# Macaron MoE kernel: even early-block count for the second expert pass, and merging one token tile per batch on the PE through diagonal gate matrices

A Trainium2 kernel in Tile, reviewed for correctness before it was run.

## The reference

~~~python
import numpy as np
import jax
import jax.numpy as jnp
def _softmax(x, axis=-1):
    return jax.nn.softmax(x, axis=axis)
def _gelu(x):
    return jax.nn.gelu(x, approximate=True)
def _silu(x):
    return jax.nn.silu(x)
def _sigmoid(x):
    return jax.nn.sigmoid(x)
def _layernorm(x, axis=-1, eps=1e-05):
    m = jnp.mean(x, axis=axis, keepdims=True)
    v = jnp.var(x, axis=axis, keepdims=True)
    return (x - m) / jnp.sqrt(v + eps)
def _scatter_add(tgt, idx, src, axis=0):
    return tgt.at[idx].add(src)
def _segment_sum(src, seg, n):
    return jax.ops.segment_sum(src, seg, n)
kernel_name = 'mk_macaron_d1_jaxref_r8_2745a8'
def setup_inputs(seed: int=0):
    np.random.seed(seed)
    _w = jnp.asarray
    def _L0_attn_setup():
        import jax, jax.numpy as jnp
        import numpy as np
        import math
        HIDDEN = 256
        NUM_HEADS = 16
        HEAD_SIZE = HIDDEN // NUM_HEADS
        BATCH = 2
        SEQ = 256
        key = jax.random.key(seed)
        k_x, k_wq, k_bq, k_wo, k_bo = jax.random.split(key, 5)
        scale_in = 1.0 / math.sqrt(HIDDEN)
        return {'x': jax.random.normal(k_x, (BATCH, SEQ, HIDDEN), dtype=jnp.float32), 'Wqkv': jax.random.normal(k_wq, (HIDDEN, 3 * HIDDEN), dtype=jnp.float32) * scale_in, 'bqkv': jax.random.normal(k_bq, (3 * HIDDEN,), dtype=jnp.float32) * 0.01, 'Wo': jax.random.normal(k_wo, (HIDDEN, HIDDEN), dtype=jnp.float32) * scale_in, 'bo': jax.random.normal(k_bo, (HIDDEN,), dtype=jnp.float32) * 0.01}
    _L0_attn_in = _L0_attn_setup()
    def _L0_ffn_setup():
        import jax, jax.numpy as jnp
        import numpy as np
        HIDDEN = 256
        N_EXPERTS = 8
        N_SHARED = 2
        TOP_K = 2
        MOE_FF = 176
        SHARED_FF = N_SHARED * MOE_FF
        SCALE = 2.5
        BATCH, SEQ = (2, 128)
        key = jax.random.key(seed)
        ks = jax.random.split(key, 8)
        s = 0.02
        return {'hidden_states': jax.random.normal(ks[0], (BATCH, SEQ, HIDDEN), jnp.float32), 'gate_w': jax.random.normal(ks[1], (N_EXPERTS, HIDDEN), jnp.float32) * s, 'shared_wg': jax.random.normal(ks[2], (SHARED_FF, HIDDEN), jnp.float32) * s, 'shared_wu': jax.random.normal(ks[3], (SHARED_FF, HIDDEN), jnp.float32) * s, 'shared_wd': jax.random.normal(ks[4], (HIDDEN, SHARED_FF), jnp.float32) * s, 'exp_wg': jax.random.normal(ks[5], (N_EXPERTS, MOE_FF, HIDDEN), jnp.float32) * s, 'exp_wu': jax.random.normal(ks[6], (N_EXPERTS, MOE_FF, HIDDEN), jnp.float32) * s, 'exp_wd': jax.random.normal(ks[7], (N_EXPERTS, HIDDEN, MOE_FF), jnp.float32) * s}
    _L0_ffn_in = _L0_ffn_setup()
    _d = {'L0_attn_x': _L0_attn_in['x'], 'L0_attn_Wqkv': _L0_attn_in['Wqkv'], 'L0_attn_bqkv': _L0_attn_in['bqkv'], 'L0_attn_Wo': _L0_attn_in['Wo'], 'L0_attn_bo': _L0_attn_in['bo'], 'L0_ffn_gate_w': _L0_ffn_in['gate_w'], 'L0_ffn_shared_wg': _L0_ffn_in['shared_wg'], 'L0_ffn_shared_wu': _L0_ffn_in['shared_wu'], 'L0_ffn_shared_wd': _L0_ffn_in['shared_wd'], 'L0_ffn_exp_wg': _L0_ffn_in['exp_wg'], 'L0_ffn_exp_wu': _L0_ffn_in['exp_wu'], 'L0_ffn_exp_wd': _L0_ffn_in['exp_wd']}
    _x0 = _d['L0_attn_x']
    _d['L0_attn_x'] = jax.random.normal(jax.random.fold_in(jax.random.key(seed), 1), (4, 512, 256), dtype=_x0.dtype)
    del _x0
    return _d
def reference(L0_attn_x, L0_attn_Wqkv, L0_attn_bqkv, L0_attn_Wo, L0_attn_bo, L0_ffn_gate_w, L0_ffn_shared_wg, L0_ffn_shared_wu, L0_ffn_shared_wd, L0_ffn_exp_wg, L0_ffn_exp_wu, L0_ffn_exp_wd):
    def _L0_attn_ref(x, Wqkv, bqkv, Wo, bo):
        import jax, jax.numpy as jnp
        import numpy as np
        import math
        HIDDEN = 256
        NUM_HEADS = 16
        HEAD_SIZE = HIDDEN // NUM_HEADS
        BATCH = 2
        SEQ = 256
        b, s, _ = x.shape
        kqv = x @ Wqkv + bqkv
        kqv = kqv.reshape(b, s, 3, NUM_HEADS, HEAD_SIZE)
        q = kqv[:, :, 0]
        k = kqv[:, :, 1]
        v = kqv[:, :, 2]
        scores = jnp.einsum('bsnh,btnh->bnst', k, q) / math.sqrt(HEAD_SIZE)
        ones = jnp.ones_like(scores)
        scores = jnp.triu(scores) + -10000.0 * jnp.tril(ones, k=-1)
        attn = jax.nn.softmax(scores, axis=2)
        out = jnp.einsum('bnkq,bknh->bqnh', attn, v)
        out = out.reshape(b, s, NUM_HEADS * HEAD_SIZE)
        return out @ Wo + bo
    def _L0_ffn_ref(hidden_states, gate_w, shared_wg, shared_wu, shared_wd, exp_wg, exp_wu, exp_wd):
        import jax, jax.numpy as jnp
        import numpy as np
        HIDDEN = 256
        N_EXPERTS = 8
        N_SHARED = 2
        TOP_K = 2
        MOE_FF = 176
        SHARED_FF = N_SHARED * MOE_FF
        SCALE = 2.5
        BATCH, SEQ = (2, 128)
        B, S, D = hidden_states.shape
        T = B * S
        xf = hidden_states.reshape(T, D)
        scores = jax.nn.sigmoid(xf @ gate_w.T)
        topk_w, topk_idx = jax.lax.top_k(scores, TOP_K)
        topk_w = topk_w / (topk_w.sum(axis=-1, keepdims=True) + 1e-20)
        topk_w = topk_w * SCALE
        shared_out = jax.nn.silu(xf @ shared_wg.T) * (xf @ shared_wu.T) @ shared_wd.T
        h = jax.nn.silu(jnp.einsum('td,efd->etf', xf, exp_wg)) * jnp.einsum('td,efd->etf', xf, exp_wu)
        all_out = jnp.einsum('etf,edf->etd', h, exp_wd)
        picked = all_out[topk_idx, jnp.arange(T)[:, None]]
        routed_out = (topk_w[..., None] * picked).sum(axis=1)
        return (shared_out + routed_out).reshape(B, S, D)
    x = L0_attn_x
    x = x + 0.5 * _L0_ffn_ref(_layernorm(x, axis=-1), L0_ffn_gate_w, L0_ffn_shared_wg, L0_ffn_shared_wu, L0_ffn_shared_wd, L0_ffn_exp_wg, L0_ffn_exp_wu, L0_ffn_exp_wd)
    x = x + _L0_attn_ref(_layernorm(x, axis=-1), L0_attn_Wqkv, L0_attn_bqkv, L0_attn_Wo, L0_attn_bo)
    x = x + 0.5 * _L0_ffn_ref(_layernorm(x, axis=-1), L0_ffn_gate_w, L0_ffn_shared_wg, L0_ffn_shared_wu, L0_ffn_shared_wd, L0_ffn_exp_wg, L0_ffn_exp_wu, L0_ffn_exp_wd)
    return x
_drawn_inputs = setup_inputs
def setup_inputs(seed=0):
    import zlib
    import numpy as np
    out = dict(_drawn_inputs(seed))
    spreads = {}
    factors = {'L0_attn_bqkv': 4.878,
     'L0_attn_bo': 5.872,
     'L0_ffn_gate_w': 8.569,
     'L0_ffn_shared_wg': 2.893,
     'L0_ffn_shared_wu': 2.862,
     'L0_ffn_shared_wd': 2.857,
     'L0_ffn_exp_wg': 2.721,
     'L0_ffn_exp_wu': 2.692,
     'L0_ffn_exp_wd': 2.679}
    for name, (base, spread) in spreads.items():
        noise = np.random.default_rng([zlib.crc32(name.encode()), seed]).standard_normal(out[name].shape)
        drawn = base * np.exp(spread * noise) if base else spread * noise
        out[name] = jnp.asarray(drawn.astype(out[name].dtype))
    for name, factor in factors.items():
        out[name] = (out[name] * factor).astype(out[name].dtype)
    return out
~~~

## The kernel before

This version passed the check below.

Parts that the change does not touch are left out, as marked.

~~~python
from contextlib import ExitStack
import concourse.bass as bass
import concourse.tile as tile
from concourse import mybir
from concourse.masks import make_causal_mask, make_identity, make_lower_triangular
from concourse._compat import with_exitstack
F32 = mybir.dt.float32
I32 = mybir.dt.int32
U32 = mybir.dt.uint32
PE = mybir.EngineType.PE
SP = mybir.EngineType.SP
AF = mybir.ActivationFunctionType
ALU = mybir.AluOpType
AX = mybir.AxisListType
PSUM = bass.MemoryType.PSUM
DRAM = bass.MemoryType.DRAM
P = 128
B = 4
S = 512
D = 256
NT = S // P
KD = D // P
H = 16
HD = 16
NG = 4
NH = 2
E = 8
FE = 176
FS = 352
NC = 3
G2 = 2 * FE
FR = FE - P
HP = P // 2
T = B * S
W = D + 16
ROWS = T + P
PADROW = E * ROWS
ALL = T * 2 // P + E - 1
EARLY = ((B - 1) * S * 2 - E * (P - 1) + P - 1) // P
FIRST, LAST = range(2)
NBS = [ALL, EARLY, ALL - EARLY]
WHOLE, SOON, REST = range(3)
MIXED = (B - 1) * S * 2 // P + E - 1 - EARLY
LAYER = [FIRST, LAST, LAST]
NB = max(NBS)
EPS = 1e-5
SCALE = 2.5
MASKED = -10000.0
DROP = -1e30
BIG = 3e38
def rows_of(c):
    return min(P, FS - c * P)
@with_exitstack
def macaron(ctx: ExitStack, tc: tile.TileContext, x_in, wqkv_in, bqkv_in, wo_in, bo_in, gate_in,
            swg_in, swu_in, swd_in, egu_in, ewd_in, out):
    nc = tc.nc
    const = ctx.enter_context(tc.tile_pool(name="const", bufs=1))
    work = ctx.enter_context(tc.tile_pool(name="work", bufs=2))
    dram = ctx.enter_context(tc.tile_pool(name="dram", bufs=1, space=DRAM))
    ps = ctx.enter_context(tc.tile_pool(name="ps", bufs=2, space=PSUM))
    ctx.enter_context(tc.manual_schedule())
    def bank(name, tag, bufs=3):
        return ps.tile([P, S], F32, tag=tag, name=name, bufs=bufs)
    def dense(name):
        return bank(name, "dense", 2)
    xs = [const.tile([P, NT, D], F32, name=f"x{b}") for b in range(B)]
    def load_x(b, eng):
        eng.dma_start(out=xs[b], in_=x_in[b].rearrange("(n p) d -> p n d", p=P))
    wsg = const.tile([P, KD, FS + E], F32, name="wsg")
    gw = wsg[:, :, FS:FS + E]
    wsu = const.tile([P, KD, FS], F32, name="wsu")
    wsd = const.tile([P, NC, D], F32, name="wsd")
    wgu = const.tile([P, KD, E * G2], F32, name="wgu")
    wd = const.tile([P, 2, E * D], F32, name="wd")
    wqkv = const.tile([P, KD, 3 * D], F32, name="wqkv")
    wo = const.tile([P, KD, D], F32, name="wo")
    bv = const.tile([P, D], F32, name="bv")
    bo = const.tile([P, D], F32, name="bo")
    bqk = const.tile([P, 2, NH], F32, name="bqk")
# ... lines 80 to 99 left out
    ident = const.tile([P, P], F32, name="ident")
    make_identity(nc, ident)
    power = const.tile([P, NT], F32, name="power")
    nc.vector.memset(power, -0.5)
    desc = const.tile([P, E], F32, name="desc")
    for e in range(E):
        nc.vector.memset(desc[:, e:e + 1], float(E - e))
    triangle = const.tile([P, S], F32, name="triangle")
    nc.gpsimd.memset(triangle, 0.0)
    make_causal_mask(nc, triangle[:, S - P:S], mask_val=DROP)
    later = const.tile([P, P], F32, name="later")
    make_lower_triangular(nc, later, val=1.0, diag=False)
    ones = const.tile([P, P], F32, name="ones")
    nc.gpsimd.memset(ones, 1.0)
    nfloor = const.tile([P, NT], F32, name="nfloor")
    nc.gpsimd.memset(nfloor, -MASKED)
    nc.gpsimd.affine_select(
        out=nfloor, in_=nfloor, compare_op=ALU.not_equal, fill=BIG,
        base=-(S - 1), pattern=[[P, NT]], channel_multiplier=1,
    )
    def numbers(pool, name, pattern, base=0, channel=0):
        t = pool.tile([P] + [n for _, n in pattern], F32, name=name)
        nc.gpsimd.iota(t, pattern=pattern, base=base, channel_multiplier=channel,
                       allow_small_or_imprecise_dtypes=True)
        return t
    token = numbers(const, "token", [[P, B * NT]], channel=1)
    first_row = numbers(const, "first_row", [[0, NT], [ROWS, E]])
    filled = numbers(const, "filled", [[P, T // P]])
    base = const.tile([P, 2 * E], F32, name="base")
    change = const.tile([P, 2 * E], F32, name="change")
    nc.gpsimd.memset(change[:, 2 * E - 1:2 * E], 0.0)
    need2 = const.tile([P, 2 * E], F32, name="need2")
    block = numbers(const, "block", [[1, NB]])
    block_row = numbers(const, "block_row", [[P, NB]])
    blank = const.tile([P, W], F32, name="blank")
    nc.gpsimd.memset(blank, 0.0)
    nc.gpsimd.iota(blank[:, D:D + 1], pattern=[[0, 1]], base=T, channel_multiplier=1,
                   allow_small_or_imprecise_dtypes=True)
    nc.gpsimd.memset(blank[:, D + 1:D + 2], -1.0)
    ticked = const.tile([1, 1], F32, name="ticked")
    warm = const.tile([P, 1], F32, name="warm")
    nc.scalar.activation(warm, ones[:, 0:1], AF.Exp)
    dispatched, returned = {}, {}
    for g in (FIRST, LAST):
        dispatched[g] = dram.tile([PADROW + P, W], F32, name=f"dispatched{g}")
        returned[g] = dram.tile([2 * T, D], F32, name=f"returned{g}")
    va = const.tile([P, NT, H, 32], F32, name="va")
    spread = [const.tile([P, NT, 4, 32], F32, name=f"spread{v}") for v in range(2)]
    own = const.tile([P, 2], F32, name="own")
    extra = const.tile([P, 2], F32, name="extra")
    qscale = const.tile([P, 2], F32, name="qscale")
    qbias = const.tile([P, 2, NH], F32, name="qbias")
    kbias = const.tile([P, 2, NH], F32, name="kbias")
# ... lines 153 to 157 left out
    def constants():
        blocks = ident.rearrange("p (r c) -> p r c", c=32)
        for v in range(2):
            nc.vector.tensor_reduce(own[:, v:v + 1], blocks[:, :, 16 * v:16 * v + 16], AX.XY, ALU.add)
# ... lines 162 to 170 left out
    def measure(b, tiles=range(NT)):
        if tiles[0] == 0:
            stats[b] = work.tile([P, NT, 2], F32, tag="mv", name="mv", bufs=4)
        for t in tiles:
            st = work.tile([P, 6], F32, tag="st", name="st", bufs=4)
            nc.vector.bn_stats(st, xs[b][:, t, :])
            nc.vector.bn_aggr(stats[b][:, t, :], st)
    def root(b):
        rs = work.tile([P, NT], F32, tag="rs", name="rs", bufs=4)
# ... lines 180 to 182 left out
    def offset(b):
        shift = work.tile([P, NT], F32, tag="nmr", name="nmr", bufs=4)
        nc.vector.scalar_tensor_tensor(shift, stats[b][:, :, 0], -1.0, roots[b], ALU.mult, ALU.mult)
        shifts[b] = shift
    def scale(b, tiles=range(NT), pool=None):
        if tiles[0] == 0:
            normed[b] = (pool or work).tile([P, NT, W], F32, tag="xn", name="xn", bufs=4 if pool else 2)
        for t in tiles:
            nc.scalar.activation(
                normed[b][:, t, 0:D], xs[b][:, t, :], AF.Identity,
                bias=shifts[b][:, t:t + 1], scale=roots[b][:, t:t + 1],
            )
    def transposed(src, k, dst):
        pt = dense("pt")
        for t in range(NT):
            nc.tensor.transpose(pt[:, t * P:(t + 1) * P], src[:, t, k * P:(k + 1) * P], ident)
        nc.scalar.copy(dst[:, k, :], pt)
    rowsT, counts, gates, tops = {}, {}, {}, {}
    moves = [[], []]
    backs = [[], []]
    SYNC = mybir.DependencyInfo(mybir.DependencyClass.Sync, mybir.DependencyReason.DATA)
# ... lines 204 to 209 left out
    def after(ins, others):
        for o in others:
            tc.add_manual_dep(ins, o.name, SYNC, reason="rows written through indices")
    def small(tag, shape=(P, NT, E), pool=None):
        if pool:
            return pool.tile(list(shape), F32, tag=f"{tag}w", name=tag)
        return work.tile(list(shape), F32, tag=tag, name=tag)
    def over(v, n):
        return v.unsqueeze(2).to_broadcast([P, n, E])
    def logits(bs, b, half):
# ... lines 220 to 223 left out
        for t in (2 * half, 2 * half + 1):
            for k in range(KD):
                nc.tensor.matmul(
                    pl[:, bs.index(b) * NT + t, :],
                    lhsT=rowsT[b][:, k, t * P:(t + 1) * P], rhs=gw[:, k, :],
                    start=(k == 0), stop=(k == KD - 1),
                )
    RIDERS = (0, B - 2, B - 1)
    AT = FS - (NC - 1) * P
    riding, lent = {}, []
    def free_tile(name):
        return lent[0].tile([P, NT, D], F32, tag="at", name=name)[:, 0:2].rearrange("p t d -> p (t d)")
    def ride(b, gs):
        if b == 0:
            lT = lent[0].tile([P, 2, H, 1 + HD], F32, tag="behind", name="lT")
# ... lines 239 to 241 left out
        else:
            lT = lent[1].tile([P, S], F32, name="lT")
        riding[b] = lT
        nc.scalar.copy(lT[AT:AT + E], gs[AT:AT + E])
    def alight(b):
        pl = dense("pl")[:, 0:NT * E].rearrange("p (t e) -> p t e", e=E)
        lT = riding.pop(b)
        for t in range(NT):
            nc.tensor.transpose(pl[:, t], lT[AT:AT + E, t * P:(t + 1) * P], ident[AT:AT + E, AT:AT + E])
        tops[(b,)] = {"pl": pl}
    def sigmoid(bs, i, pool=None):
# ... lines 253 to 286 left out
    def count(group, b):
        if b == 0:
            counts[group] = const.tile([P, B * NT + 1, E], F32, name=f"counts{group}")
# ... lines 290 to 299 left out
    def rank(group, b):
# ... lines 301 to 304 left out
        both = r["both"]
        nc.tensor.matmul(pp, lhsT=later, rhs=both.rearrange("p t e -> p (t e)"), start=True, stop=False)
        nc.tensor.matmul(pp, lhsT=ones, rhs=cum.rearrange("p t e -> p (t e)"), start=False, stop=True)
        row = small("r_row")
        nc.vector.tensor_tensor(row, pp.rearrange("p (t e) -> p t e", e=E), first_row, ALU.add)
# ... lines 310 to 313 left out
        at = r["at"] = work.tile([P, 2, NT], U32, tag="r_at", name="r_at")
        nc.vector.tensor_copy(at, dest)
    def gate(group, b):
# ... lines 317 to 321 left out
        g = work.tile([P, 2, NT], F32, tag="gate", name="gate", bufs=B + 1)
        nc.vector.scalar_tensor_tensor(
            g, best, 0.5 * SCALE, rec.unsqueeze(1).to_broadcast([P, 2, NT]), ALU.mult, ALU.mult
        )
        gates[group, b] = g
    def send(group, b, i):
        t, n = i // 2, i % 2
# ... lines 329 to 334 left out
        apart(f"moved{group}", moves[group], ins)
        if group == LAST and b == B - 1:
            apart("late", [], ins)
    def value(ap, engine, top):
# ... lines 339 to 343 left out
    def plan(run, pool=None):
# ... lines 345 to 347 left out
        def small(name, shape, dt=F32, keep=False):
            if pool or keep:
                return (pool or work).tile(list(shape), dt, tag=f"p_{name}{run}", name=f"p_{name}", bufs=1)
# ... lines 351 to 354 left out
        total = dense("total")[:, 0:E]
        nc.tensor.matmul(total, lhsT=ones, rhs=counts[group][:, tiles], start=True, stop=True)
        if run != SOON:
            def padded(rows):
# ... lines 359 to 362 left out
            padded(slice(PADROW, PADROW + P))
            pads = small("pads", (P, E), I32, True)
            nc.vector.tensor_tensor(pads, total, first_row[:, 0], ALU.add)
            for e in range(E):
# ... lines 367 to 412 left out
        nc.vector.scalar_tensor_tensor(row, ex, float(ROWS), row, ALU.mult, ALU.add)
        rows_i = small("rows", (P, nb), I32, True)
        nc.vector.tensor_scalar(rows_i, row, float(PADROW), None, ALU.min)
        gu_i = small("gu", (P, nb), I32, True)
        nc.vector.tensor_scalar(gu_i, ex, E - 1.0, float(G2), ALU.min, ALU.mult)
        d_i = small("d", (P, nb), I32, True)
        nc.vector.tensor_scalar(d_i, ex, E - 1.0, float(D), ALU.min, ALU.mult)
        number = small("number", (P, nb), keep=True)
        nc.vector.tensor_scalar(number, ex, -1.0, float(E), ALU.mult, ALU.add)
        tables[run] = rows_i, gu_i, d_i, number
# ... lines 423 to 431 left out
    def experts(fp, runs, beside):
        pairs = [(r, list(range(j, min(j + 2, NBS[r])))) for r in runs for j in range(0, NBS[r], 2)]
        AHEAD = 3
        xbs, wrs, ids, xTs, hTs = {}, {}, {}, {}, {}
        hbs = [fp.tile([P, 3, P], F32, name=f"hb{i}") for i in range(2)]
        for hb in hbs:
            nc.vector.memset(hb[:, 1], 0.0)
        def load(p):
            g, js = pairs[p]
            xb = fp.tile([P, 2, W], F32, tag="xb", name="xb", bufs=5)
# ... lines 442 to 448 left out
            if len(js) > 1:
                wr = wrs[p] = fp.tile([P, D], F32, tag="wr", name="wr", bufs=AHEAD + 4)
                o = value(tables[g][2][0:1, js[1]:js[1] + 1], SP, (E - 1) * D)
                nc.sync.dma_start(out=wr[HP:HP + FR], in_=ewd_in[P:FE, bass.ds(o, D)])
        def turn_rows(p):
            g, js = pairs[p]
            xb, n, j = xbs.pop(p), len(js), js[0]
            pt = bank("xt", "b").rearrange("p (i k q) -> p i k q", i=2, k=KD)
            for i in range(n):
                for k in range(KD):
                    nc.tensor.transpose(pt[:, i, k], xb[:, i, k * P:(k + 1) * P], ident)
            xT = fp.tile([P, 2, KD, P], F32, tag="xT", name="xT", bufs=2)
            nc.scalar.copy(xT[:, 0:n], pt[:, 0:n])
            xTs[p] = xT
            second = fp.tile([P, 2], F32, tag="second", name="second", bufs=3)
# ... lines 464 to 466 left out
            to = fp.tile([P, 2], U32, tag="to", name="to", bufs=6)
# ... lines 468 to 471 left out
        def gate_up(p):
            g, js = pairs[p]
            xT, n = xTs.pop(p), len(js)
            a = fp.tile([P, 2, FE], F32, tag="ab", name="ab", bufs=2)
            hb = hbs[p % 2]
            gus = []
            for i, j in enumerate(js):
                gu = bank("gu", "a")
                gus.append(gu)
                o = value(tables[g][1][0:1, j:j + 1], PE, (E - 1) * G2)
                for k in range(KD):
                    nc.tensor.matmul(
                        gu[:, 0:G2], lhsT=xT[:, i, k], rhs=wgu[:, k, bass.ds(o, G2)],
                        start=(k == 0), stop=(k == KD - 1),
# ... lines 486 to 494 left out
        def turn_hidden(p):
            hb, n = hbs[p % 2], len(pairs[p][1])
            pt = dense("ht").rearrange("p (c q) -> p c q", q=P)
            for c in range(n + 1):
                nc.tensor.transpose(pt[:, c], hb[:, c], ident)
            hT = fp.tile([P, 3, P], F32, tag="hT", name="hT", bufs=2)
            nc.vector.tensor_copy(hT[:, 0:n + 1], pt[:, 0:n + 1])
            hTs[p] = hT
        def down(p):
            g, js = pairs[p]
            hT, n, to = hTs.pop(p), len(js), ids.pop(p)
            pys = [bank("yb", "b")[:, 0:D] for _ in js]
            os = [value(tables[g][2][0:1, j:j + 1], PE, (E - 1) * D) for j in js]
            for i, o in enumerate(os):
                nc.tensor.matmul(pys[i], lhsT=hT[:, 2 * i], rhs=wd[:, 0, bass.ds(o, D)], start=True, stop=False)
            rests = [wd[0:FR, 1, bass.ds(os[0], D)]]
            if n > 1:
                rests.append(wrs.pop(p)[HP:HP + FR])
            for i, rest in enumerate(rests):
                r = slice(i * HP, i * HP + FR)
                nc.tensor.matmul(pys[i], lhsT=hT[r, 1], rhs=rest, start=False, stop=True)
            y = fp.tile([P, 2, D], F32, tag="yb", name="yb", bufs=3)
            for i in range(n):
                (nc.vector.tensor_copy if i else nc.scalar.copy)(y[:, i], pys[i])
                tick()
                layer = LAYER[g]
                apart(f"back{layer}", backs[layer], nc.gpsimd.indirect_dma_start(
                    out=returned[layer][:], out_offset=bass.IndirectOffsetOnAxis(ap=to[:, i:i + 1], axis=0),
                    in_=y[:, i], in_offset=None, bounds_check=2 * T - 1, oob_is_err=False,
                ).ins)
                if g == REST and js[i] >= MIXED:
                    for k in range(2 * (B - 1)):
                        apart(f"others{k}", [], backs[layer][-1])
        N = len(pairs)
        for p in range(AHEAD):
            load(p)
        for s in range(N + 3):
            if s + AHEAD < N:
                load(s + AHEAD)
            for f, p in ((turn_rows, s), (gate_up, s - 1), (turn_hidden, s - 2), (down, s - 3)):
                if 0 <= p < N:
                    f(p)
            for f, *args in beside.get(s, ()):
                f(*args)
    fetched = {}
    def fetch(group, b, pool=None, both=False, parts=((0, 1), (2, 3)), ns=(0, 1)):
        if ns[0] == 0:
            fetched[group, b] = (pool or work).tile(
                [P, 2, NT, D], F32, tag="ys", name="ys", bufs=B - 1 if pool else 1
            )
        ys = fetched[group, b]
        for ts in parts:
            for n in ns:
                lo, size = n * T + b * S + ts[0] * P, len(ts) * P
                ins = (nc.scalar if both and n else nc.sync).dma_start(
                    out=ys[:, n, ts[0]:ts[-1] + 1],
                    in_=returned[group][lo:lo + size, :].rearrange("(t p) d -> p t d", p=P),
                ).ins
                if group == LAST and b < B - 1:
                    apart(f"others{2 * b + n}", [], ins)
                after(ins, backs[group])
    def merge(group, b, t):
        for n in range(2):
            nc.vector.scalar_tensor_tensor(
                xs[b][:, t], fetched[group, b][:, n, t], gates[group, b][:, n, t:t + 1], xs[b][:, t],
                ALU.mult, ALU.add,
            )
    def weighted(group, b, i):
        t, n = i // 2, i % 2
        y = fetched[group, b][:, n, t]
        nc.scalar.mul(y, y, gates[group, b][:, n, t:t + 1])
    def joined(group, b, i):
        t, n = i // 2, i % 2
        nc.gpsimd.tensor_tensor(xs[b][:, t], xs[b][:, t], fetched[group, b][:, n, t], ALU.add)
    def store(b, q, eng=None):
        (eng or nc.sync).dma_start(
            out=out[b, 2 * q * P:(2 * q + 2) * P, :].rearrange("(n p) d -> p n d", p=P),
            in_=xs[b][:, 2 * q:2 * q + 2],
        )
    hs, pending, waiting, late = {}, [], [], []
    UNITS = NC + 2
    def shared(b, i, silu, ring):
        xnT = rowsT[b]
        if i < NC:
            c, m = i, rows_of(i)
            gs = []
            def products(n):
                w = (wsg, wsu)[n]
                gs.append(bank("gs", "a"))
                rider = n == 0 and c == NC - 1 and late and b in RIDERS
                cols = m + E if rider else m
                for k in range(KD):
                    nc.tensor.matmul(
                        gs[-1][:cols], lhsT=w[:, k, c * P:c * P + cols], rhs=xnT[:, k, :],
                        start=(k == 0), stop=(k == KD - 1),
                    )
                if rider:
                    ride(b, gs[-1])
            def gated():
                h = hs[b, c] = work.tile([P, S], F32, tag="h", name="h", bufs=NC + 1)
                if silu:
                    nc.scalar.activation(h[:m], gs[0][:m], AF.Silu)
                else:
                    nc.scalar.activation(h[:m], gs[0][:m], AF.Tanh, scale=0.5)
                    nc.vector.scalar_tensor_tensor(h[:m], h[:m], 1.0, gs[0][:m], ALU.add, ALU.mult)
                nc.vector.scalar_tensor_tensor(
                    h[:m], h[:m], 1.0 if silu else 0.5, gs[1][:m], ALU.mult, ALU.mult
                )
            return products, gated
        q = i - NC
        po = (bank("po", "a") if ring else dense("po")).rearrange("p (i d) -> p i d", d=D)
        def products(i):
            t = 2 * q + i
            for c in range(NC):
                m = rows_of(c)
                nc.tensor.matmul(
                    po[:, i, :], lhsT=hs[b, c][:m, t * P:(t + 1) * P], rhs=wsd[:m, c, :],
                    start=(c == 0), stop=(c == NC - 1),
                )
        def added():
            xv = xs[b][:, 2 * q:2 * q + 2, :]
            nc.vector.scalar_tensor_tensor(xv, po, 0.5, xv, ALU.mult, ALU.add)
        return products, added
    def flush():
        while pending:
            pending.pop(0)()
    def fill(silu=True, lag=1, ring=False):
        flush()
        products, post = shared(*waiting.pop(0), silu, ring)
        for n in range(2):
            products(n)
        pending.append(post)
        if not lag:
            flush()
    def wait_in_order(units):
        late.append(units)
        waiting.extend(units)
    opened = []
    def half_fill(silu=True, ring=False):
        if not opened:
            flush()
            opened.append(shared(*waiting.pop(0), silu, ring))
            opened[0][0](0)
# ... lines 638 to 650 left out
    LEAD = 10
    PER = 2 * NT
    TILES = [0, 3, 2, 1]
    def attention(ap, beside):
# ... lines 655 to 657 left out
        def turn_in(b, k):
            if k == 0:
                xnTs[b] = work.tile([P, KD, S], F32, tag="xnT", name="xnT")
            transposed(normed[b], k, xnTs[b])
        def project(b, half, s, k):
            if k == 0:
                pqs[b] = dense("pq")
            pq, c0 = pqs[b], s * D + half * P
            nc.tensor.matmul(
                pq, lhsT=wqkv[:, k, c0:c0 + P], rhs=xnTs[b][:, k, :], start=(k == 0), stop=(k == KD - 1)
            )
# ... lines 669 to 671 left out
            to = ap.tile([P, 2, S], F32, tag=name, name=name, bufs=3)
# ... lines 673 to 679 left out
        def values(b, i, n):
# ... lines 681 to 683 left out
            for k in range(KD):
                nc.tensor.matmul(
                    pv[:, n], lhsT=xnTs[b][:, k, t * P:(t + 1) * P],
                    rhs=wqkv[:, k, 2 * D:3 * D], start=(k == 0), stop=(k == KD - 1),
# ... lines 688 to 694 left out
        def behind(b):
            bh = ap.tile([P, 2, H, 1 + HD], F32, tag="behind", name="behind")
# ... lines 697 to 700 left out
        def bias(b, q):
            xv = xs[b][:, 2 * q:2 * q + 2]
            nc.gpsimd.tensor_tensor(xv, xv, bo.unsqueeze(1).to_broadcast([P, 2, D]), ALU.add)
        def rows(r):
            return slice(32 * r, 32 * r + 32)
        def max_pair(w, pair):
            b, g, t = w // 16, w // 4 % 4, TILES[w % 4]
            half, v, n = g // 2, g % 2, (t + 1) * P
            if w % 16 == 0 and pair == 0:
                mxs[b] = ap.tile([P, NT, H], F32, tag="mx", name="mx", bufs=2)
            h = 4 * g + 2 * pair
            scs = []
            for i in range(2):
                r = rows(2 * pair + i)
                scs.append(bank("sm", "a")[:, :n])
                nc.tensor.matmul(
                    scs[i], lhsT=qs[b, half][r, v, t * P:n], rhs=ks[b, half][r, v, 0:n],
                    start=True, stop=True,
                )
            for i, sc in enumerate(scs):
# ... lines 721 to 730 left out
        def shift(j):
# ... lines 732 to 734 left out
            for t in range(NT):
                nc.tensor.transpose(pm[:, t * P:(t + 1) * P], sp[:, t].rearrange("p r c -> p (r c)"), ident)
            nc.vector.tensor_tensor(q[:, g % 2], q[:, g % 2], pm, ALU.add)
        def exp_pair(w, pair):
            b, g, c = w // 16, w // 4 % 4, w % 4
            half, v, n = g // 2, g % 2, S - c * P
            if w not in prs:
                prs[w] = ap.tile([P, 4, n], F32, tag=f"pr{c}", name=f"pr{c}", bufs=2 if c < 1 else 1)
            pr = prs[w]
            for i in (2 * pair, 2 * pair + 1):
                sc = bank("se", "b")
                nc.tensor.matmul(
                    sc[:, :n], lhsT=ks[b, half][rows(i), v, c * P:(c + 1) * P],
                    rhs=qs[b, half][rows(i), v, c * P:S], start=True, stop=True,
                )
                nc.scalar.activation(pr[:, i], sc[:, :n], AF.Exp)
            dg = pr[:, 2 * pair:2 * pair + 2, 0:P]
            nc.gpsimd.affine_select(
                out=dg, in_=dg, compare_op=ALU.is_ge, fill=0.0,
                base=0, pattern=[[0, 2], [1, P]], channel_multiplier=-1,
            )
        def weigh(j, c):
# ... lines 757 to 761 left out
            for r in range(4):
                nc.tensor.matmul(
                    av[rows(r), c * P:S], lhsT=va[:, c, 4 * g + r, :], rhs=pr[:, r],
                    start=(c == 0), stop=(c == NT - 1),
                )
            if c == NT - 1:
                if g == 0:
                    oTs[b] = ap.tile([P, NG, S], F32, tag="oT", name="oT")
                nc.scalar.copy(oTs[b][:, g, :], av)
        def masked_weight(b):
            we = ap.tile([P, NT, H], F32, tag="we", name="we", bufs=1)
# ... lines 773 to 778 left out
            os[b] = ap.tile([P, NT, H, 1 + HD], F32, tag="o", name="o")
        def masked(b, t):
            pw = dense("pw")[:, 0:H * (1 + HD)].rearrange("p (h d) -> p h d", d=1 + HD)
            nc.tensor.matmul(pw, lhsT=later, rhs=va[:, t, :, 0:1 + HD], start=True, stop=(t == NT - 1))
            if t < NT - 1:
                nc.tensor.matmul(pw, lhsT=ones, rhs=sums[b][t], start=False, stop=True)
            nc.vector.tensor_tensor(
                os[b][:, t], pw, wes[b][:, t].unsqueeze(2).to_broadcast([P, H, 1 + HD]), ALU.mult
            )
        def normalize(b, t):
            if t == 0:
                ats[b] = ap.tile([P, NT, D], F32, tag="at", name="at")
            pa = dense("pa")
            for g in range(NG):
                nc.tensor.transpose(pa[:, g * P:(g + 1) * P], oTs[b][:, g, t * P:(t + 1) * P], ident)
            o = os[b][:, t]
            nc.vector.tensor_tensor(o, o, pa.rearrange("p (h d) -> p h d", d=32)[:, :, 0:1 + HD], ALU.add)
            rc = ap.tile([P, H], F32, tag="rc", name="rc", bufs=2)
# ... lines 797 to 801 left out
        def turn(b, k):
            if k == 0:
                aTs[b] = work.tile([P, KD, S], F32, tag="fT", name="aT")
            transposed(ats[b], k, aTs[b])
        def output(b, i, n):
# ... lines 807 to 809 left out
            for k in range(KD):
                nc.tensor.matmul(
                    py[:, n], lhsT=aTs[b][:, k, t * P:(t + 1) * P], rhs=wo[:, k, :],
                    start=(k == 0), stop=(k == KD - 1),
                )
            if n == 1:
                xv = xs[b][:, 2 * i:2 * i + 2]
                nc.vector.tensor_tensor(xv, xv, py, ALU.add)
        def at_round(s, f, *args):
            beside.setdefault(s, []).append((f, args))
        NW = 16 * B
# ... lines 821 to 868 left out
        for _ in range(5):
            fill()
        for t in (0, 1):
            merge(FIRST, 0, t)
        for i in range(NT, 2 * NT):
            weighted(FIRST, 0, i)
            joined(FIRST, 0, i)
        measure(0)
        root(0)
        fill()
        offset(0)
        scale(0)
        flush()
        for k in range(KD):
            turn_in(0, k)
        fill(ring=True)
        for half in range(2):
            for s in range(2):
                if (half, s) != (1, 1):
                    for k in range(KD):
                        project(0, half, s, k)
        flush()
        for k in range(KD):
            at_round(-LEAD, project, 0, 1, 1, k)
# ... lines 893 to 901 left out
        for i in range(2, 2 * NT):
            send(LAST, b - 1, i)
        arrived.extend(moves[LAST])
        gate(LAST, b - 1)
        fill()
        fill()
        for t in range(NT):
            normalize(b, t)
        fill()
        for k in range(KD):
            turn(b, k)
        fill(lag=0)
        for n in range(2):
            output(b, 0, n)
        measure(b, (0, 1))
        fill()
        for n in range(2):
            output(b, 1, n)
        measure(b, (2, 3))
        root(b)
    def turn_out(b, k, pool=None, tag="fT"):
        if k == 0:
            rowsT[b] = (pool or work).tile([P, KD, S], F32, tag=tag, name="fT", bufs=2)
        transposed(normed[b], k, rowsT[b])
    def start(fp):
        def turned(b):
            for k in range(KD):
                turn_out(b, k, fp if b < 2 else None)
        def scored(bs):
            for b in bs:
# ... lines 932 to 945 left out
        def units(n):
            for _ in range(n):
                fill()
        wait_with(*range(B))
        measure(0)
        root(0)
        measure(1, (0, 1))
        offset(0)
        scale(0, pool=fp)
        measure(1, (2, 3))
        root(1)
        turned(0)
        offset(1)
        scale(1, pool=fp)
        measure(2)
        root(2)
# ... lines 962 to 968 left out
        for b in (2, 3):
            scale(b, pool=fp)
        blanks()
        choose((0,))
# ... lines 973 to 979 left out
        scatter(1)
        sigmoid((2, 3), 0, fp)
        units(1)
        choose((2, 3), fp)
        units(2)
        for b in (2, 3):
            scatter(b)
        units(1)
        plan(WHOLE, fp)
        units(2)
        constants()
        units(6)
        flush()
    kept = dram.tile([P, KD, S], F32, name="kept")
    def keep(b):
        nc.sync.dma_start(out=kept, in_=rowsT[b])
    def fetch_kept(b):
        rowsT[b] = work.tile([P, KD, S], F32, tag="xnT", name="kT")
        nc.sync.dma_start(out=rowsT[b], in_=kept)
    with tc.tile_pool(name="experts0", bufs=1) as fp:
        start(fp)
        experts(fp, [WHOLE], {})
    beside = {}
    def at_round(s, f, *args):
        beside.setdefault(s, []).append((f, args))
    for b in range(1, B):
        r0 = 8 * NT * b
        at_round(r0 - 44 if b > 1 else -LEAD, fetch, FIRST, b)
        for i in range(2 * NT):
            at_round(r0 - 39 + i, weighted, FIRST, b, i)
            at_round(r0 - 38 + i, joined, FIRST, b, i)
        for t in range(NT):
            at_round(r0 - 36 + 2 * t, measure, b, (t,))
# ... lines 1013 to 1016 left out
    for b in range(B - 2):
# ... lines 1018 to 1033 left out
        at_round(r0 + 75, top, (b,), 1)
        at_round(r0 + 76, count, LAST, b)
        at_round(r0 + 76, label, b)
        at_round(r0 + 77, rank, LAST, b)
        for i in range(2 * NT):
            at_round(r0 + 78 + i, send, LAST, b, i)
        at_round(r0 + 86, gate, LAST, b)
    b, r0 = B - 2, 8 * NT * (B - 2)
    for t in range(NT):
# ... lines 1043 to 1045 left out
    for i in range(2):
        at_round(r0 + 53 + i, scale, b, (2 * i, 2 * i + 1))
        at_round(r0 + 55, turn_out, b, i)
        at_round(r0 + 59 + i, sigmoid, (b,), i)
        at_round(r0 + 63, send, LAST, b, i)
    for n in range(2):
        at_round(r0 + 60 + n, top, (b,), n)
    at_round(r0 + 61, count, LAST, b)
    at_round(r0 + 61, label, b)
    at_round(r0 + 62, rank, LAST, b)
    at_round(r0 + 63, plan, SOON)
    at_round(70, wait_in_order, [(0, i) for i in (2, 0, 1, 3, 4)])
    for s in (71, 76, 80, 86, 93):
        at_round(s, fill, False, 0)
    at_round(102, keep, 1)
    at_round(113, fetch_kept, 1)
# ... lines 1062 to 1064 left out
    ])
    for s in (118, 119, 121, 122, 123, 124, 125, 127):
        at_round(s, half_fill, False, True)
    at_round(122, alight, 2)
    with tc.tile_pool(name="attention", bufs=1) as ap:
        lent.append(ap)
        attention(ap, beside)
    with tc.tile_pool(name="experts2", bufs=1) as fp:
        lent.append(fp)
        b = B - 1
        steps = {}
        def at_step(s, f, *args):
            steps.setdefault(s, []).append((f, *args))
        at_step(0, offset, b)
        at_step(0, scale, b)
        at_step(0, fill, True, 0)
        for k in range(KD):
            at_step(1, turn_out, b, k, None, "xnT")
        at_step(2, fill, True, 0)
        at_step(3, alight, b)
        at_step(3, sigmoid, (b,), 0)
        at_step(3, sigmoid, (b,), 1)
        for n in range(2):
            at_step(3, top, (b,), n)
        at_step(3, count, LAST, b)
        at_step(3, label, b)
        at_step(4, rank, LAST, b)
        at_step(4, plan, REST, fp)
        for i in range(2 * NT):
            at_step(4 + i // NT, send, LAST, b, i)
        at_step(4, gate, LAST, b)
        for at in (5, 8):
            at_step(at, fill, True, 0)
        n = (NBS[SOON] + 1) // 2 + (NBS[REST] + 1) // 2
        def first_tiles(c):
            for t in range(NT - 1):
                merge(LAST, c, t)
        def last_tile(c):
            for i in (2 * NT - 2, 2 * NT - 1):
                weighted(LAST, c, i)
                joined(LAST, c, i)
        for c in range(B - 1):
            at_step(n - 2, fetch, LAST, c, fp if c else None, False, (range(NT),))
        at_step(n + 1, first_tiles, 0)
        tiles = ((0,), (3,), (1,), (2,))
        at_step(n + 2, fetch, LAST, b, fp, True, tiles, (0,))
        at_step(n + 2, fill)
        for c in (0, 1):
            at_step(n + 2, last_tile, c)
        at_step(n + 2, first_tiles, 1)
        at_step(n + 2, fill)
        at_step(n + 2, fetch, LAST, b, fp, True, tiles, (1,))
        at_step(n + 2, last_tile, 2)
        at_step(n + 2, first_tiles, 2)
        at_step(n + 2, flush)
        for c in range(B - 1):
            for q in range(2):
                at_step(n + 2, store, c, q)
        experts(fp, [SOON, REST], steps)
        for i in (2 * NT - 2, 2 * NT - 1):
            weighted(LAST, b, i)
            joined(LAST, b, i)
        merge(LAST, b, 0)
        merge(LAST, b, 1)
        store(b, 0)
        merge(LAST, b, 2)
        store(b, 1)
def kernel(**inputs):
    import numpy as np
    import concourse.bacc as bacc
    from concourse.bass_utils import run_bass_kernel_spmd
    a = {k.split("_", 1)[1]: np.asarray(v) for k, v in inputs.items()}
    heads = np.arange(D).reshape(NH, 4, 2, HD).transpose(0, 2, 1, 3).reshape(D)
    cols = np.concatenate([np.arange(2 * D), 2 * D + heads])
    given = {
        "x": a["attn_x"],
        "wqkv": a["attn_Wqkv"][:, cols],
        "bqkv": a["attn_bqkv"][cols],
        "wo": a["attn_Wo"][heads],
        "bo": a["attn_bo"],
        "gate": a["ffn_gate_w"].T,
        "swg": a["ffn_shared_wg"].T,
        "swu": a["ffn_shared_wu"].T,
        "swd": a["ffn_shared_wd"].T,
        "egu": np.concatenate([a["ffn_exp_wg"], a["ffn_exp_wu"]], axis=1).reshape(E * G2, D).T,
        "ewd": a["ffn_exp_wd"].transpose(2, 0, 1).reshape(FE, E * D),
    }
    nc = bacc.Bacc("TRN2", target_bir_lowering=False, num_devices=1)
    arrays, args = {}, []
    for name, v in given.items():
        v = np.ascontiguousarray(v)
        arrays[f"in_{name}"] = v
        args.append(nc.dram_tensor(f"in_{name}", v.shape, mybir.dt.from_np(v.dtype), kind="ExternalInput").ap())
    args.append(nc.dram_tensor("out", (B, S, D), F32, kind="ExternalOutput").ap())
    with tile.TileContext(nc) as tc:
        macaron(tc, *args)
    r = run_bass_kernel_spmd(nc, [arrays], core_ids=[0])
    return r.results[0]["out"]
~~~

## The change

The second expert pass is split into blocks whose rows are complete before the last batch arrives (SOON) and the remainder (REST). Rounding `EARLY` down to an even number makes every SOON step a full pair. The tail is also rebalanced. For token tile `NT - 2` of each batch, the two expert outputs are weighted and added to the residual by three accumulating matmuls against diagonal gate matrices and the identity, and ScalarE copies the sum back. This takes work off the vector engine near the final stores.

~~~diff
--- before.py
+++ after.py
@@ -35,9 +35,9 @@
 W = D + 16
 ROWS = T + P
 PADROW = E * ROWS
 ALL = T * 2 // P + E - 1
-EARLY = ((B - 1) * S * 2 - E * (P - 1) + P - 1) // P
+EARLY = ((B - 1) * S * 2 - E * (P - 1) + P - 1) // P // 2 * 2
 FIRST, LAST = range(2)
 NBS = [ALL, EARLY, ALL - EARLY]
 WHOLE, SOON, REST = range(3)
 MIXED = (B - 1) * S * 2 // P + E - 1 - EARLY
@@ -535,9 +535,9 @@
                 if 0 <= p < N:
                     f(p)
             for f, *args in beside.get(s, ()):
                 f(*args)
-    fetched = {}
+    fetched, diagonals = {}, {}
     def fetch(group, b, pool=None, both=False, parts=((0, 1), (2, 3)), ns=(0, 1)):
         if ns[0] == 0:
             fetched[group, b] = (pool or work).tile(
                 [P, 2, NT, D], F32, tag="ys", name="ys", bufs=B - 1 if pool else 1
@@ -565,8 +565,20 @@
         nc.scalar.mul(y, y, gates[group, b][:, n, t:t + 1])
     def joined(group, b, i):
         t, n = i // 2, i % 2
         nc.gpsimd.tensor_tensor(xs[b][:, t], xs[b][:, t], fetched[group, b][:, n, t], ALU.add)
+    def weights_across(group, b, t, pool):
+        dg = diagonals[b] = pool.tile([P, 2, P], F32, tag="dg", name="dg", bufs=B)
+        for n in range(2):
+            nc.scalar.mul(dg[:, n], ident, gates[group, b][:, n, t:t + 1])
+    def merge_products(group, b, t):
+        pz = bank("pz", "b")[:, 0:D]
+        for n in range(2):
+            nc.tensor.matmul(
+                pz, lhsT=diagonals[b][:, n], rhs=fetched[group, b][:, n, t], start=(n == 0), stop=False
+            )
+        nc.tensor.matmul(pz, lhsT=ident, rhs=xs[b][:, t], start=False, stop=True)
+        nc.scalar.copy(xs[b][:, t], pz)
     def store(b, q, eng=None):
         (eng or nc.sync).dma_start(
             out=out[b, 2 * q * P:(2 * q + 2) * P, :].rearrange("(n p) d -> p n d", p=P),
             in_=xs[b][:, 2 * q:2 * q + 2],
@@ -1096,39 +1108,41 @@
         for at in (5, 8):
             at_step(at, fill, True, 0)
         n = (NBS[SOON] + 1) // 2 + (NBS[REST] + 1) // 2
         def first_tiles(c):
-            for t in range(NT - 1):
+            for t in range(NT - 2):
                 merge(LAST, c, t)
         def last_tile(c):
             for i in (2 * NT - 2, 2 * NT - 1):
                 weighted(LAST, c, i)
                 joined(LAST, c, i)
         for c in range(B - 1):
             at_step(n - 2, fetch, LAST, c, fp if c else None, False, (range(NT),))
+        for c in range(B):
+            at_step(n - 8 + c, weights_across, LAST, c, NT - 2, fp)
         at_step(n + 1, first_tiles, 0)
         tiles = ((0,), (3,), (1,), (2,))
         at_step(n + 2, fetch, LAST, b, fp, True, tiles, (0,))
         at_step(n + 2, fill)
-        for c in (0, 1):
-            at_step(n + 2, last_tile, c)
+        at_step(n + 2, last_tile, 0)
+        at_step(n + 2, merge_products, LAST, 0, NT - 2)
+        at_step(n + 2, last_tile, 1)
+        at_step(n + 2, fill)
         at_step(n + 2, first_tiles, 1)
-        at_step(n + 2, fill)
+        at_step(n + 2, flush)
+        at_step(n + 2, merge_products, LAST, 1, NT - 2)
         at_step(n + 2, fetch, LAST, b, fp, True, tiles, (1,))
+        at_step(n + 2, merge_products, LAST, 2, NT - 2)
         at_step(n + 2, last_tile, 2)
         at_step(n + 2, first_tiles, 2)
-        at_step(n + 2, flush)
         for c in range(B - 1):
             for q in range(2):
                 at_step(n + 2, store, c, q)
         experts(fp, [SOON, REST], steps)
-        for i in (2 * NT - 2, 2 * NT - 1):
-            weighted(LAST, b, i)
-            joined(LAST, b, i)
-        merge(LAST, b, 0)
-        merge(LAST, b, 1)
+        last_tile(b)
+        first_tiles(b)
         store(b, 0)
-        merge(LAST, b, 2)
+        merge_products(LAST, b, NT - 2)
         store(b, 1)
 def kernel(**inputs):
     import numpy as np
     import concourse.bacc as bacc
~~~

## The check

The check is the build for the chip, then a run in the instruction-level simulator with its race detector on. The run must end, and the outputs must be finite and agree with the reference within bounds. The ways it can end:

A. it passes
B. a data race: two accesses to the same memory (SBUF, PSUM or DRAM) that nothing orders, a PSUM bank conflict among them
C. a semaphore race: a wait that different increments can meet, or an increment or clear that is not ordered with a wait and can change what the wait sees
D. deadlock or hang: instructions wait on each other for ever, whether the build finds the cycle, the simulator stops, or the run times out
E. NaN or inf turns up in an output or on the way
F. wrong values: finite, but they differ from the reference by more than the check allows
G. a read of memory that was never written or still holds another tile's data, or an access out of bounds
H. the build refuses the kernel: no space, an operand or instruction that the hardware rules do not allow, or a check of the builder such as low-precision accumulation
I. the chip stops the program with an error

## The review, before the run

**Counts.** `EARLY` goes from 2183 // 128 = 17 to 16, and `NBS` from [39, 17, 22] to [39, 16, 23]. `MIXED` goes from 14 to 15. SOON has 8 pairs instead of 9 and REST has 12 instead of 11, so `n` stays 20 and every step number in the tail stands. At least 17 full blocks are guaranteed, so 16 is a legal prefix.

**Early fetch against returned rows.** The fetches of batches 0..2 are traced at step n-2 = 18, after `down(15)`. Pair 15 is now REST blocks 14 and 15, so all blocks below `MIXED` = 15 are in `backs` when `after(ins, backs[group])` runs. Safe.

**Dispatched rows against REST loads (least trust).**
- At step s the loop first calls `load(s + AHEAD)` with AHEAD = 3, and runs `beside.get(s)` last.
- The last batch is sent by `at_step(4 + i // NT, send, LAST, b, i)`. Sends 0..3 (tiles 0, 1) are in step 4 and sends 4..7 (tiles 2, 3) in step 5.
- Before the change, the first REST pair was p = 9. It was loaded at the head of step 6, after all eight sends.
- Now the first REST pair is p = 8, loaded at the head of step 5, ahead of sends 4..7. `plan(REST)` ran in step 4, so the tables exist and nothing stops the load at build time.
- The load can only depend on sends already traced. The later sends see it as an earlier reader, so ordinary tracking makes them wait for it. That is orderly, but the wrong way round.

**Do REST blocks 0 and 1 need those rows?** The ordering code in `plan` is not shown. If SOON takes full blocks in expert order, these are the partly filled blocks of the first experts.
- Three batches give an expert about 3072 / 8 = 384 rows, exactly three blocks.
- An expert slightly above 384 leaves a nearly empty block of about 100 slots. Tiles 0 and 1 of the last batch supply only about 64 rows, so the rest comes from unsent tiles 2 and 3.
- An expert slightly below 384 is filled in time. Both blocks escape only perhaps one time in four.

**What is read.** `dispatched[LAST]` is its own DRAM tile. The blank pads appear to start at the final `total`, so they would not cover the unsent rows. Those rows were never written and hold NaN in the simulator, token label included. NaN enters `xb`, the transposes and the `to` indices. The proper rows of `returned` are then left unwritten or receive NaN, and the merge carries that into the output. If the load were exempt from tracking, this would be a race instead.

**New merge.**
- `lhsT=diagonals[b][:, n]` is diagonal, so the product is gate times row. The identity matmul adds the residual.
- The start and stop flags form one group in one bank. Tag "b" has three slots, and the final `down` comes earlier in the order.
- `gates[LAST, 3]` is set at step 4 and the diagonals at steps 12..15. The "gate" tag has five slots, so all four LAST gates live.
- Tiles 0, 1 (`first_tiles`), 2 (`merge_products`) and 3 (`last_tile`) are each merged once per batch, before the matching `store`.
- The two fills and the flush keep their count, and the dense banks alternate over two slots.

**Single last pair.** REST now ends in a one-block pair, the path WHOLE already used.

**Space.** `dg` adds 4 KiB to experts2, about 67 KiB in visible tiles plus plan scratch. The attention pool in the same space already takes at least 71 KiB. It is close but probably fits.

**Numerics.** All matmuls are fp32, so the bounds are not threatened.

Chances: A 24%, B 12%, C 1%, D 2%, E 40%, F 8%, G 9%, H 3%, I 1%.

Forecast: E

## The result

The version produced NaN or inf.

~~~text
NonfiniteError: dispatched1_155 has 19040 nan elements, 54.6875%
~~~

## The repair

A later version passed the same check. Against the failing version:

~~~diff
--- before.py
+++ after.py
@@ -1097,19 +1097,19 @@
         at_step(3, sigmoid, (b,), 0)
         at_step(3, sigmoid, (b,), 1)
         for n in range(2):
             at_step(3, top, (b,), n)
         at_step(3, count, LAST, b)
         at_step(3, label, b)
         at_step(4, rank, LAST, b)
         at_step(4, plan, REST, fp)
         for i in range(2 * NT):
-            at_step(4 + i // NT, send, LAST, b, i)
+            at_step(4, send, LAST, b, i)
         at_step(4, gate, LAST, b)
         for at in (5, 8):
             at_step(at, fill, True, 0)
         n = (NBS[SOON] + 1) // 2 + (NBS[REST] + 1) // 2
         def first_tiles(c):
             for t in range(NT - 2):
                 merge(LAST, c, t)
         def last_tile(c):
             for i in (2 * NT - 2, 2 * NT - 1):
~~~

## Why

The cause is the new `EARLY` line acting on a step number that did not move with it. `EARLY = ((B - 1) * S * 2 - E * (P - 1) + P - 1) // P // 2 * 2` gives 16 where the old line gave 17. `pairs` is built two blocks at a time for each run, so SOON shrinks from nine pairs (the last holding one block) to eight. The first pair of REST moves from p = 9 to p = 8.

In `experts`, pairs 0 to 2 are loaded before the loop. After that each step s begins with `if s + AHEAD < N:` and `load(s + AHEAD)`, with `AHEAD = 3`. The entries of `beside.get(s, ())` run at the end of the same step. So pair p is loaded at the head of step p - 3.

- Before the change, the first REST load came at the head of step 6.
- After the change, it comes at the head of step 5.

The last batch's rows are sent by `at_step(4 + i // NT, send, LAST, b, i)`. With `t, n = i // 2, i % 2`, sends 0 to 3 (tiles 0 and 1) run in step 4. Sends 4 to 7 (tiles 2 and 3) run at the end of step 5. The old first REST load followed all eight sends. The new one precedes the last four. `plan(REST)` has already run in step 4, so the block tables exist and the load goes ahead. Nothing printed makes it wait for sends that come later in the code.

The message fits this order. 19040 elements at 54.6875% means a read of 34816 elements, which is 128 rows of `W` = 272, or one block. 19040 / 272 is exactly 70, so the count equals 70 whole rows of 128. `dispatched1` is `dispatched[LAST]`. The four late sends carry 4 × 128 = 512 rows over eight experts, a mean of 64 per expert, so 70 missing rows in one expert's block is a natural figure. Memory never written is NaN in the simulator, and the check stopped at a read of the dispatched rows.

Only pair 8, REST blocks 0 and 1, is exposed. Pair 9 loads at the head of step 6, after every send.

The repair changes one line, to `at_step(4, send, LAST, b, i)`. All eight sends now precede step 5, and so precede the first REST load in code order. That is a cure: the rows are sent before they are read, and nothing is filled in or masked. The later version keeps the even `EARLY`, `weights_across`, `merge_products` and the rebalanced tail, and passes, so none of those is at fault by itself. The even `EARLY` did harm beside the old send steps, and the check passed with it beside the new ones.

The evidence does not settle which of REST blocks 0 and 1 raised the error, nor which expert it belonged to. The read of the dispatched rows in `load`, any waits on it and most of `plan` are among the lines left out. The link to sends 4 to 7 rests on the step count, the row arithmetic and the passing repair.

## On a chip

Yes, this would harm a chip run too: the load stands before the four sends and nothing printed makes it wait for them, so the block can be computed on whatever the DRAM tile held. The results for the missing rows may then never be written, which gives wrong outputs that need not be NaN. This rests on the code and was not run on a chip.

## The review in hindsight

The review was right in letter and place. The deciding step was counting the first REST pair as p = 8, "loaded at the head of step 5, ahead of sends 4..7". That came from setting `load(s + AHEAD)` at the top of the step against `beside.get(s)` at the bottom. It also tested whether blocks 0 and 1 need those rows, and described a block only partly filled by tiles 0 and 1. The 70 missing rows of 128 agree with a partly filled block, though the review's rough figures (about 100 open slots, about 64 rows supplied) would leave only about 36 missing.

One detail differs. The review traced NaN on through `xb`, the transposes and the `to` indices to the output, while the tool stopped at the read of the dispatched rows, before any of that. The "one time in four" estimate was an inference about lines not printed, and the run did not test it. The placing of the pads was read from the printed `nc.vector.tensor_tensor(pads, total, first_row[:, 0], ALU.add)`, while the writes that use it are not printed; the 70 NaN rows agree with pads that do not cover the unsent rows. The rest of the review, on the new merge, the counts and the space, is consistent with the later version passing.

## What to carry to other kernels

When a change alters how many blocks or pairs a pipelined loop has, recompute the step at which each item is prefetched and compare it with every hard-coded step that produces the item's data. A step number that does not depend on the count will not move with it. Within one step, check whether the prefetch runs before or after the side work, because an order that held by a single step can flip. When a NaN message gives a count and a percentage, divide them into whole rows and blocks: that can tell how large a piece was read and how much of it was NaN, and whole missing rows point to memory that had not been written.
